# A change to a kernel

A Trainium2 kernel in raw Bass. Each change is traced through the code before it is run; then its result is given, and at the end why.

## The inputs

From the reference program:

~~~python
kernel_name = 'mk_gnn_resnorm_d2_gnn_r8_65d094'
~~~

The reference program's inputs, by name, type and shape:

~~~text
x: float32 [12500, 32]
src: int32 [400000]
dst: int32 [400000]
edge_attr_3: float32 [400000, 3]
edge_attr_4: float32 [400000, 4]
edge_weight: float32 [400000]
L0_gnn_W1: float32 [64, 64]
L0_gnn_b1: float32 [64]
L0_gnn_W2: float32 [64, 128]
L0_gnn_b2: float32 [128]
L0_gnn_W3: float32 [128, 64]
L0_gnn_b3: float32 [64]
L0_gnn_W4: float32 [64, 32]
L0_gnn_b4: float32 [32]
L1_gnn_w1: float32 [1, 64]
L1_gnn_b1: float32 [64]
L1_gnn_w2: float32 [64, 384]
L1_gnn_b2: float32 [384]
~~~

## The kernel

This version passes the check below. Parts that the changes do not touch are left out, as marked.

~~~python
import concourse.bass as bass
from concourse import mybir
from contextlib import ExitStack
from math import factorial, pi, sqrt
FP32 = mybir.dt.float32
I32 = mybir.dt.int32
U32 = mybir.dt.uint32
ALU = mybir.AluOpType
ACT = mybir.ActivationFunctionType
AX = mybir.AxisListType
NODES, EDGES = 12500, 400000
D, H, H2 = 32, 64, 128
MUL, RH = 8, 64
P = 128
TILES = EDGES // P
GT = 5
GE = GT * P
GROUPS = TILES // GT
W = 64
U = 5
BLOCKS = GROUPS // U
NQ, NC = 125, 100
RQ = TILES // NQ
# ... lines 24 to 29 stand in the diff
N1 = sqrt(4 * pi) * sqrt(3.0) / sqrt(MUL + MUL * 3)
Y0 = 0.5 / sqrt(pi)
C1 = sqrt(3.0 / (4.0 * pi))
C2A = 0.5 * sqrt(15.0 / pi)
A00 = N0 * Y0
A01 = N0 * C1 / sqrt(3.0)
A10 = N1 * C1 / sqrt(3.0)
A110 = N1 * Y0 / sqrt(3.0)
A111 = N1 * C1 / sqrt(6.0)
A2 = N1 * C2A / sqrt(10.0)
def spread(ap, axis, n):
    ap = ap.unsqueeze(axis)
    shape = list(ap.shape)
    shape[axis] = n
    return ap.broadcast_to(shape)
def turns(eng, lag):
    peeled = 2 if lag else 1
    for b in range(peeled):
        for k in range(U):
            yield b, k
    with eng.Fori(peeled, BLOCKS) as b:
        for k in range(U):
            yield b, k
    for k in range(lag):
        yield BLOCKS, k
def live(b, k, lag):
    return not isinstance(b, int) or 0 <= b * U + k - lag < GROUPS
def slot(k, lag):
    return (k - lag) % U
def wait_groups(eng, sem, sweep, count, per_group=1):
    if not isinstance(count, int) or count > 0:
        eng.wait_ge(sem, (sweep * GROUPS + count) * per_group)
def wait_slot(eng, sem, sweep, b, k, lag, dmas=1):
    rounds = b + (k - lag) // U + 1
    if not isinstance(rounds, int) or rounds > 0:
        eng.wait_ge(sem[slot(k, lag)], (sweep * BLOCKS + rounds) * (16 * dmas))
def build(nc, t, out):
    ctx = ExitStack()
    with ctx:
        def sb(c, name, shape, dt=FP32):
            return c.enter_context(nc.sbuf_tensor(name, shape, dt))
        def pb(c, name):
            return c.enter_context(nc.psum_tensor(name, [128, 512], FP32))
        def sem(name):
            return ctx.enter_context(nc.semaphore(name))
        a_table = nc.dram_tensor("a_table", [PADN, H], FP32, kind="Internal").ap()
        b_table = nc.dram_tensor("b_table", [NODES, H], FP32, kind="Internal").ap()
        x1_table = nc.dram_tensor("x1_table", [NODES, D], FP32, kind="Internal").ap()
        base_dram = nc.dram_tensor("base_dram", [1, GROUPS], FP32, kind="Internal").ap()
        span_dram = nc.dram_tensor("span_dram", [1, NQ], FP32, kind="Internal").ap()
        ident = sb(ctx, "ident", [P, P])
        iota_row = sb(ctx, "iota_row", [P, W])
        iota_col = sb(ctx, "iota_col", [P, 1])
        eps_col = sb(ctx, "eps_col", [P, 1])
        dst_rel = sb(ctx, "dst_rel", [P, TILES])
        src_f = sb(ctx, "src_f", [P, TILES])
        x_nodes = sb(ctx, "x_nodes", [NQ, NC * D])
        base_bc = sb(ctx, "base_bc", [P, GROUPS])
        base_col = sb(ctx, "base_col", [W, GROUPS])
        base_i = sb(ctx, "base_i", [1, GROUPS], I32)
        sweeps_i = sb(ctx, "sweeps_i", [P, 1], I32)
        moved = sb(ctx, "moved", [P, 1])
        w2_sb = sb(ctx, "w2_sb", [H, H2])
        w3_sb = sb(ctx, "w3_sb", [H2, H])
        w4_sb = sb(ctx, "w4_sb", [H + 1, D + 1])
        b2_col = sb(ctx, "b2_col", [H2, 1])
        b3_bc = sb(ctx, "b3_bc", [P, H])
# ... lines 97 to 104 stand in the diff
        dve_setup = sem("dve_setup")
        memo = {"v": 0}
        def link(ins):
            memo["v"] += 1
            ins.then_inc(link_v, 1)
            nc.vector.wait_ge(link_v, memo["v"])
        setup = ExitStack()
        with setup:
            rows_i = sb(setup, "rows_i", [NQ, RQ * P], I32)
            rows_f = sb(setup, "rows_f", [NQ, RQ * P])
            rows2_i = sb(setup, "rows2_i", [NQ, RQ * P], I32)
            rows2_f = rows2_i[:, :].bitcast(FP32)
            ab = sb(setup, "ab", [NQ, 2, NC * H])
            x_t = sb(setup, "x_t", [D, 2, 4 * NQ])
            w1_top = sb(setup, "w1_top", [D, H])
            w1_ab = sb(setup, "w1_ab", [D, 2 * H])
            b1_bc = sb(setup, "b1_bc", [P, H])
            r_raw = sb(setup, "r_raw", [RH + 1, 384])
            zero = sb(setup, "zero", [W, H])
# ... lines 124 to 129 left out
            iota_i = sb(setup, "iota_i", [P, W], I32)
            iotc_i = sb(setup, "iotc_i", [P, 1], I32)
            ps = [pb(setup, f"ps_setup{i}") for i in range(4)]
# ... lines 133 to 151 left out
            with nc.Block() as block:
                @block.sync
                def _(sp):
# ... lines 155 to 157 left out
                    for dst, src in (
                        (w1_top[:, :], t["L0_gnn_W1"][0:D, :]),
                        (w1_ab[:, H:2 * H], t["L0_gnn_W1"][D:2 * D, :]),
                        (w2_sb[:, :], t["L0_gnn_W2"]),
                        (w3_sb[:, :], t["L0_gnn_W3"]),
                        (w4_sb[0:H, 0:D], t["L0_gnn_W4"]),
                        (w4_sb[H:H + 1, 0:D], t["L0_gnn_b4"].rearrange("(a n) -> a n", a=1)),
# ... lines 165 to 167 left out
                        (r_raw[0:RH, :], t["L1_gnn_w2"]),
                        (r_raw[RH:RH + 1, :], t["L1_gnn_b2"].rearrange("(a n) -> a n", a=1)),
                    ):
                        sp.dma_start(dst, src).then_inc(weights_in, 16)
                    sp.dma_start(rows2_i[:, :], t["src"].rearrange("(q n) -> q n", q=NQ)).then_inc(src_in, 16)
                    sp.wait_ge(gmin_ready, 1)
                    sp.wait_ge(span_ready, 1)
                    sp.dma_start(base_dram.rearrange("a (q k) -> (a q) k", q=NQ), gmin[:, :]).then_inc(base_out, 16)
                    sp.dma_start(span_dram.rearrange("a (q k) -> (a q) k", q=NQ), span[:, :]).then_inc(base_out, 16)
                    sp.wait_ge(base_out, 32)
                    sp.dma_start(base_bc[:, :], base_dram.broadcast_to([P, GROUPS])).then_inc(base_in, 16)
                    sp.dma_start(span_row[:, :], span_dram.broadcast_to([P, NQ])).then_inc(base_in, 16)
                    sp.wait_ge(ab_copied, NB4)
                    sp.dma_start(a_table[0:NODES, :].rearrange("(q c) h -> q (c h)", q=NQ), ab[:, 0, :]).then_inc(tables_out, 16)
                    sp.dma_start(b_table.rearrange("(q c) h -> q (c h)", q=NQ), ab[:, 1, :]).then_inc(tables_out, 16)
                    sp.dma_start(a_table[NODES:PADN, :], zero[:, :]).then_inc(tables_out, 16)
                    sp.wait_ge(tables_out, 48)
# ... lines 185 to 195 stand in the diff
                    act.dma_start(b3_bc[:, :], spread(t["L0_gnn_b3"], 0, P)).then_inc(loaded, 16)
                    act.wait_ge(src_in, 16)
                    nc.scalar.activation(rows2_f, rows2_i[:, :], ACT.Copy).then_inc(src_ready, 1)
                    for b in range(NB4):
                        act.wait_ge(xt_made, b + 1)
                        if b >= 2:
                            act.wait_ge(ab_made, b - 1)
                        nc.scalar.copy(x_t[:, b % 2, :], ps[b % 2][0:D, 0:4 * NQ]).then_inc(xt_copied, 1)
                @block.vector
                def _(dve):
                    nc.vector.memset(w4_sb[:, :], 0.0).then_inc(link_v, 1)
                    memo["v"] += 1
                    dve.wait_ge(link_v, memo["v"])
                    nc.vector.memset(w4_sb[H:H + 1, D:D + 1], 1.0).then_inc(fills, 4)
                    nc.vector.memset(r_w1[:, :], 0.0).then_inc(fills, 1)
                    nc.vector.memset(r_b1[:, :], 1.0).then_inc(fills, 1)
                    nc.vector.memset(zero[:, :], 0.0).then_inc(fills, 1)
                    nc.vector.memset(eps_col[:, :], EPS).then_inc(fills, 1)
                    dve.wait_ge(setup_ids, 3)
                    nc.vector.tensor_copy(iota_row[:, :], iota_i[:, :])
# ... lines 216 to 219 left out
                    nc.vector.tensor_reduce(gmin[:, :], groups, AX.X, ALU.min).then_inc(gmin_ready, 1)
                    link(nc.vector.tensor_reduce(gmax[:, :], groups, AX.X, ALU.max))
                    dve.wait_ge(gmin_ready, 1)
                    link(nc.vector.tensor_tensor(gmax[:, :], gmax[:, :], gmin[:, :], ALU.subtract))
                    nc.vector.tensor_reduce(span[:, :], gmax[:, :], AX.X, ALU.max).then_inc(span_ready, 1)
# ... lines 225 to 227 left out
                    vec = r_w2[:, 256:384].rearrange("h (u t v) -> h u t v", u=8, t=2)
# ... lines 229 to 232 left out
                    link(nc.vector.tensor_scalar(rt, k3[:, :, :, 2], -A2 / 3.0, None, ALU.mult))
                    nc.vector.tensor_scalar(mix[:, 0, :, 0, :], flat(2), A10, None, ALU.mult)
                    nc.vector.tensor_scalar(mix[:, 0, :, 1, :], k3[:, :, :, 2], A2, None, ALU.mult)
                    nc.vector.tensor_scalar(mix[:, 1, :, 0, :], flat(0), A00, None, ALU.mult)
                    nc.vector.tensor_scalar(mix[:, 1, :, 1, :], flat(1), A01, None, ALU.mult)
                    nc.vector.scalar_tensor_tensor(out=vec[:, :, 0, :], in0=k3[:, :, :, 0], scalar=A110, in1=rt,
                                                   op0=ALU.mult, op1=ALU.add)
                    link(nc.vector.tensor_scalar(vec[:, :, 1, :], k3[:, :, :, 1], A111, None, ALU.mult))
                    dve.wait_ge(base_in, 32)
                    link(nc.vector.tensor_copy(base_i[:, :], base_bc[0:1, :]))
                    nc.vector.tensor_scalar(base_col[:, :], base_bc[0:W, :], iota_col[0:W, :], None, ALU.add)
                    link(nc.vector.tensor_reduce(span_row[:, 0:1], span_row[:, :], AX.X, ALU.max))
                    link(nc.vector.tensor_copy(span_i[:, :], span_row[:, 0:1]))
                    link(nc.vector.tensor_scalar(span_i[:, :], span_i[:, :], 6, None, ALU.logical_shift_right))
                    link(nc.vector.tensor_scalar(sweeps_i[:, :], span_i[:, :], 1, None, ALU.add))
                    link(nc.vector.tensor_scalar(moved[:, :], sweeps_i[:, :], float(W), None, ALU.mult))
                    dve.wait_ge(loaded, 32)
                    bias4 = spread(b1_bc[0:NQ, :], 1, 4)
                    for b in range(NB4):
                        dve.wait_ge(ab_made, b + 1)
                        pv = ps[2 + b % 2][0:NQ, :].rearrange("q (c z h) -> q c z h", c=4, z=2)
                        av = ab[:, :, b * 4 * H:(b + 1) * 4 * H].rearrange("q z (c h) -> q z c h", c=4)
                        nc.vector.tensor_tensor(av[:, 0], pv[:, :, 0, :], bias4, ALU.add)
                        nc.vector.tensor_copy(av[:, 1], pv[:, :, 1, :]).then_inc(ab_copied, 1)
                    for b in range(2 * 7):
                        n = min(4, RQ - 4 * (b % 7))
                        dve.wait_ge(idx_tr, b + 1)
                        target = (dst_rel, src_f)[b // 7][:, :].rearrange("p (q k) -> p k q", k=RQ)
                        nc.vector.tensor_copy(target[:, 4 * (b % 7):4 * (b % 7) + n, :],
                                              ps[b % 2][:, 0:n * NQ].rearrange("p (k q) -> p k q", k=n)).then_inc(idx_copied, 1)
                    dve.wait_ge(idx_copied, 14)
                    rel = dst_rel[:, :].rearrange("p (g j) -> p g j", j=GT)
                    link(nc.vector.tensor_tensor(rel, rel, spread(base_bc[:, :], 2, GT),
                                                 ALU.subtract))
                @block.tensor
                def _(pe):
# ... lines 269 to 271 left out
                    def columns(b):
# ... lines 273 to 275 left out
                        for j in range(4):
                            last = nc.tensor.matmul(ps[2 + b % 2][0:NQ, j * 2 * H:(j + 1) * 2 * H],
                                                    x_t[:, b % 2, j * NQ:(j + 1) * NQ], w1_ab[:, :], start=True, stop=True)
                        last.then_inc(ab_made, 1)
                    for b in range(NB4):
                        if b >= 2:
                            pe.wait_ge(xt_copied, b - 1)
                        for j in range(4):
                            c = 4 * b + j
                            last = nc.tensor.transpose(ps[b % 2][0:D, j * NQ:(j + 1) * NQ],
                                                       x_nodes[:, c * D:(c + 1) * D], ident[0:NQ, 0:NQ])
                        last.then_inc(xt_made, 1)
# ... lines 288 to 293 left out
                    for b in range(2 * 7):
# ... lines 295 to 297 left out
                        for j in range(min(4, RQ - 4 * (b % 7))):
                            k = 4 * (b % 7) + j
                            last = nc.tensor.transpose(ps[b % 2][:, j * NQ:(j + 1) * NQ], rows[:, k * P:(k + 1) * P],
                                                       ident[0:NQ, 0:NQ])
                        last.then_inc(idx_tr, 1)
        acc = sb(ctx, "acc", [H + 1, PADN])
        gathers_begun = sem("gathers_begun")
        def move_windows(dve, swept):
            nc.vector.tensor_scalar(dst_rel[:, :], dst_rel[:, :], float(-W), None, ALU.add)
            nc.vector.tensor_scalar(base_col[:, :], base_col[:, :], float(W), None, ALU.add)
            nc.vector.tensor_scalar(base_i[:, :], base_i[:, :], W, NODES, ALU.add, ALU.min).then_inc(swept, 1)
        l0 = ExitStack()
        with l0:
            dst_t = sb(l0, "dst_t", [W, U, GE], I32)
            a_win = sb(l0, "a_win", [W, U, H])
            b_rows = sb(l0, "b_rows", [P, U, GT, H])
            pick_t = sb(l0, "pick_t", [W, U, GE])
            pick = sb(l0, "pick", [P, U, GT, W])
# ... lines 316 to 319 left out
            ps_h1 = [pb(l0, "ps_h1a"), pb(l0, "ps_h1b")]
            ps_h2 = [pb(l0, "ps_h2a"), pb(l0, "ps_h2b")]
            ps_h3 = pb(l0, "ps_h3")
            ps_sum = pb(l0, "ps_sum0")
# ... lines 324 to 328 left out
            pick_made = sem("pick_made")
# ... lines 330 to 336 left out
            sum_made = sem("sum_made")
            sum_added = sem("sum_added")
# ... lines 339 to 341 left out
            with nc.Block() as block:
                @block.sync
                def _(sp):
                    dst_rows = t["dst"].unsqueeze(0)
                    sweeps = sp.value_load(sweeps_i[0:1, 0:1], min_val=1, max_val=256)
                    with sp.Fori(0, sweeps) as s:
                        sp.wait_ge(swept, s + 1)
                        for b, k in turns(sp, 0):
                            g = b * U + k
                            wait_groups(sp, pick_t_made, s, g - U + 1)
                            sp.dma_start(dst_t[:, k, :], dst_rows[:, bass.ds(g * GE, GE)].broadcast_to([W, GE]))\
                                .then_inc(dst_t_in[k], 16)
                            wait_groups(sp, h1_made, s, g - U + 1)
                            base = sp.value_load(base_i[0:1, bass.ds(g, 1)], min_val=0, max_val=NODES)
                            sp.dma_start(a_win[:, k, :], a_table[bass.ds(base, W), :]).then_inc(a_win_in[k], 16)
                @block.gpsimd
                def _(pool):
                    sweeps = pool.value_load(sweeps_i[0:1, 0:1], min_val=1, max_val=256)
                    with pool.Fori(0, sweeps) as s:
                        pool.wait_ge(swept, s + 1)
                        for b, k in turns(pool, 0):
# ... lines 363 to 366 left out
                            for j in range(GT):
                                nc.gpsimd.indirect_dma_start(
                                    out=b_rows[:, k, j, :], out_offset=None, in_=b_table,
                                    in_offset=bass.IndirectOffsetOnAxis(ap=idx[:, k, j:j + 1], axis=0),
                                ).then_inc(b_rows_in[k], 16)
                @block.scalar
                def _(act):
                    sweeps = act.value_load(sweeps_i[0:1, 0:1], min_val=1, max_val=256)
                    with act.Fori(0, sweeps) as s:
                        act.wait_ge(swept, s + 1)
                        for b, k in turns(act, 4):
                            g = b * U + k
                            if live(b, k, 0):
                                wait_slot(act, b_rows_in, s, b - 1, k, 0, GT)
                                nc.scalar.activation(idx[:, k, :], src_f[:, bass.ds(g * GT, GT)], ACT.Copy).then_inc(idx_ready, 1)
                            if live(b, k, 2):
                                z = slot(k, 2)
                                wait_groups(act, h1_made, s, g - 2 + 1)
                                wait_groups(act, h2_made, s, g - 2 - U + 1)
                                for (lo, hi), ps in zip(halves, ps_h1):
                                    last = nc.scalar.activation(h1[:, z, lo * P:hi * P], ps[0:H, 0:(hi - lo) * P], ACT.Relu)
                                last.then_inc(h1_relu, 1)
                            if live(b, k, 3):
                                z = slot(k, 3)
                                wait_groups(act, h2_made, s, g - 3 + 1)
                                wait_groups(act, h3_made, s, g - 3 - U + 1)
                                for (lo, hi), ps in zip(halves, ps_h2):
                                    last = nc.scalar.activation(h2[:, z, lo * P:hi * P], ps[:, 0:(hi - lo) * P], ACT.Relu,
                                                                bias=b2_col[:, :])
                                last.then_inc(h2_relu, 1)
                            if live(b, k, 4):
                                z = slot(k, 4)
                                wait_groups(act, h3_biased, s, g - 4 + 1)
                                wait_groups(act, sum_made, s, g - 4 - U + 1)
# ... lines 401 to 403 left out
                def _(pe):
                    sweeps = pe.value_load(sweeps_i[0:1, 0:1], min_val=1, max_val=256)
                    with pe.Fori(0, sweeps) as s:
                        pe.wait_ge(swept, s + 1)
                        for b, k in turns(pe, 3):
                            g = b * U + k
                            if live(b, k, 0):
# ... lines 411 to 414 left out
                                for (lo, hi), ps in zip(halves, ps_h1):
                                    for j in range(lo, hi):
                                        nc.tensor.matmul(ps[0:H, (j - lo) * P:(j - lo + 1) * P], b_rows[:, k, j, :],
                                                         ident[:, :], start=(j == lo), stop=False)
                                    last = nc.tensor.matmul(ps[0:H, 0:(hi - lo) * P], a_win[:, k, :], pick_t[:, k, lo * P:hi * P],
                                                            start=False, stop=True)
                                last.then_inc(h1_made, 1)
                            if live(b, k, 1):
                                z = slot(k, 1)
                                wait_groups(pe, h1_relu, s, g - 1 + 1)
                                wait_groups(pe, h2_relu, s, g - 1)
                                for (lo, hi), ps in zip(halves, ps_h2):
                                    last = nc.tensor.matmul(ps[:, 0:(hi - lo) * P], w2_sb[:, :], h1[:, z, lo * P:hi * P],
                                                            start=True, stop=True)
                                last.then_inc(h2_made, 1)
                            if live(b, k, 2):
                                z = slot(k, 2)
                                wait_groups(pe, h2_relu, s, g - 2 + 1)
                                wait_groups(pe, h3_biased, s, g - 2)
                                for j in range(GT):
                                    last = nc.tensor.matmul(ps_h3[:, j * H:(j + 1) * H], h2[:, z, j * P:(j + 1) * P], w3_sb[:, :],
                                                            start=True, stop=True)
                                last.then_inc(h3_made, 1)
                            if live(b, k, 3):
                                z = slot(k, 3)
                                wait_groups(pe, h3_relu, s, g - 3 + 1)
                                wait_groups(pe, pick_made, s, g - 3 + 1)
                                wait_groups(pe, sum_added, s, g - 3)
                                if isinstance(b, int) and b == 0:
                                    pe.wait_ge(cleared, 2)
                                for j in range(GT):
                                    last = nc.tensor.matmul(ps_sum[0:H + 1, 0:W], h3[:, z, j, :], pick[:, z, j, :],
                                                            start=(j == 0), stop=(j == GT - 1))
                                last.then_inc(sum_made, 1)
                @block.vector
                def _(dve):
# ... lines 451 to 454 left out
                    sweeps = dve.value_load(sweeps_i[0:1, 0:1], min_val=1, max_val=256)
                    with dve.Fori(0, sweeps) as s:
                        dve.wait_ge(swept, s + 1)
                        for b, k in turns(dve, 4):
                            g = b * U + k
                            if live(b, k, 0):
                                wait_slot(dve, dst_t_in, s, b, k, 0)
                                wait_groups(dve, h1_made, s, g - U + 1)
                                nc.vector.tensor_scalar(pick_t[:, k, :], dst_t[:, k, :], base_col[:, bass.ds(g, 1)], None,
                                                        ALU.is_equal).then_inc(pick_t_made, 1)
                                wait_groups(dve, sum_made, s, g - U + 1)
                                nc.vector.tensor_tensor(pick[:, k], spread(dst_rel[:, bass.ds(g * GT, GT)], 2, W),
                                                        spread(iota_row[:, :], 1, GT), ALU.is_equal).then_inc(pick_made, 1)
                            if live(b, k, 3):
                                z = slot(k, 3)
                                wait_groups(dve, h3_made, s, g - 3 + 1)
                                wait_groups(dve, h3_relu, s, g - 3 - U + 1)
                                nc.vector.tensor_tensor(h3_raw[:, z, :].rearrange("p (j h) -> p j h", j=GT),
                                                        ps_h3[:, 0:GT * H].rearrange("p (j h) -> p j h", j=GT),
                                                        spread(b3_bc[:, :], 1, GT), ALU.add).then_inc(h3_biased, 1)
                            if live(b, k, 4):
                                base = dve.value_load(base_i[0:1, bass.ds(g - 4, 1)], min_val=0, max_val=NODES)
                                wait_groups(dve, sum_made, s, g - 4 + 1)
                                wait_groups(dve, sum_added, s, g - 4)
                                nc.vector.tensor_tensor(acc[:, bass.ds(base, W)], acc[:, bass.ds(base, W)],
                                                        ps_sum[0:H + 1, 0:W], ALU.add).then_inc(sum_added, 1)
                        wait_groups(dve, sum_added, s, GROUPS)
                        move_windows(dve, swept)
        def node_step(last):
            step = ExitStack()
            n_out = D if last else D + 1
            tag = "1" if last else "0"
            chunks = [(c, min(15, NC - c)) for c in range(0, NC, 15)]
            with step:
                y = sb(step, "y" + tag, [NQ, NC, n_out])
                sq = sb(step, "sq" + tag, [NQ, NC, D])
                stat = sb(step, "stat" + tag, [NQ, 4, NC])
                ps = [pb(step, f"ps_node{tag}{i}") for i in range(2)]
# ... lines 493 to 498 left out
                with nc.Block() as block:
                    @block.tensor
                    def _(pe):
                        for n, (c0, cn) in enumerate(chunks):
                            if n >= 2:
                                pe.wait_ge(out_copied, n - 1)
                            for c in range(c0, c0 + cn):
                                lo = (c - c0) * n_out
                                if last:
                                    mm = nc.tensor.matmul(ps[n % 2][0:NQ, lo:lo + n_out], acc[0:D, c:NODES:NC],
                                                          ident[0:D, 0:D], start=True, stop=True)
                                else:
                                    mm = nc.tensor.matmul(ps[n % 2][0:NQ, lo:lo + n_out], acc[:, c:NODES:NC],
                                                          w4_sb[:, :], start=True, stop=True)
                            mm.then_inc(out_made, 1)
                    @block.scalar
                    def _(act):
                        act.wait_ge(spread_made, 1)
                        nc.scalar.activation(stat[:, 2, :], stat[:, 1, :], ACT.Sqrt, bias=eps_col[0:NQ, :], scale=1.0 / D)\
                            .then_inc(root_made, 1)
                    @block.vector
                    def _(dve):
                        for n, (c0, cn) in enumerate(chunks):
                            dve.wait_ge(out_made, n + 1)
                            nc.vector.tensor_copy(y[:, c0:c0 + cn, :], ps[n % 2][0:NQ, 0:cn * n_out].rearrange("q (c d) -> q c d", c=cn))\
                                .then_inc(out_copied, 1)
                        dve.wait_ge(out_copied, len(chunks))
                        yd = y[:, :, 0:D]
                        xv = x_nodes[:, :].rearrange("q (c d) -> q c d", c=NC)
                        if not last:
                            link(nc.vector.tensor_scalar(stat[:, 0, :], y[:, :, D], 1.0, None, ALU.max))
                            link(nc.vector.reciprocal(stat[:, 3, :], stat[:, 0, :]))
                            link(nc.vector.tensor_tensor(yd, yd, spread(stat[:, 3, :], 2, D), ALU.mult))
                        link(nc.vector.tensor_tensor(yd, yd, xv, ALU.add))
                        link(nc.vector.tensor_reduce(stat[:, 0, :], yd, AX.X, ALU.add))
                        link(nc.vector.tensor_scalar(stat[:, 0, :], stat[:, 0, :], 1.0 / D, None, ALU.mult))
                        link(nc.vector.tensor_tensor(yd, yd, spread(stat[:, 0, :], 2, D), ALU.subtract))
                        link(nc.vector.tensor_tensor(sq[:, :, :], yd, yd, ALU.mult))
                        nc.vector.tensor_reduce(stat[:, 1, :], sq[:, :, :], AX.X, ALU.add).then_inc(spread_made, 1)
                        dve.wait_ge(root_made, 1)
                        link(nc.vector.reciprocal(stat[:, 3, :], stat[:, 2, :]))
                        nc.vector.tensor_tensor(xv, yd, spread(stat[:, 3, :], 2, D), ALU.mult).then_inc(normed, 1)
                    @block.sync
                    def _(sp):
                        target = out if last else x1_table
# ... lines 544 to 547 left out
        unit = sb(ctx, "unit", [P, 3, TILES])
        prep = ExitStack()
        with prep:
# ... lines 551 to 553 left out
            ps = [pb(prep, f"ps_unit{i}") for i in range(2)]
# ... lines 555 to 562 left out
            with nc.Block() as block:
# ... lines 564 to 568 left out
                def _(pe):
                    pe.wait_ge(attr_in, 16)
                    for m, (n, c, k0, kn) in enumerate(turns_n):
                        if m >= 2:
                            pe.wait_ge(axis_copied, m - 1)
                        for k in range(k0, k0 + kn):
                            last = nc.tensor.transpose(ps[m % 2][:, (k - k0) * NQ:(k - k0 + 1) * NQ], attr_rows[:, k, :, c],
                                                       ident[0:NQ, 0:NQ])
                        last.then_inc(axis_turned, 1)
# ... lines 578 to 582 left out
                def _(dve):
                    nc.vector.memset(acc[0:D, :], 0.0)
                    nc.vector.tensor_scalar(dst_rel[:, :], dst_rel[:, :], moved[:, 0:1], None, ALU.add)
                    nc.vector.tensor_copy(base_i[:, :], base_bc[0:1, :])
                    for m, (n, c, k0, kn) in enumerate(turns_n):
                        dve.wait_ge(axis_turned, m + 1)
                        nc.vector.tensor_copy(unit[:, n, :].rearrange("p (q k) -> p k q", k=RQ)[:, k0:k0 + kn, :],
                                              ps[m % 2][:, 0:kn * NQ].rearrange("p (k q) -> p k q", k=kn)).then_inc(axis_copied, 1)
                    dve.wait_ge(axis_copied, len(turns_n))
                    nc.vector.tensor_tensor(norm[:, :], unit[:, 0, :], unit[:, 0, :], ALU.mult)
                    link(nc.vector.tensor_tensor(part[:, :], unit[:, 1, :], unit[:, 1, :], ALU.mult))
                    link(nc.vector.tensor_tensor(norm[:, :], norm[:, :], part[:, :], ALU.add))
                    link(nc.vector.tensor_tensor(part[:, :], unit[:, 2, :], unit[:, 2, :], ALU.mult))
                    nc.vector.tensor_tensor(norm[:, :], norm[:, :], part[:, :], ALU.add).then_inc(squares_made, 1)
                    dve.wait_ge(norm_made, 1)
                    link(nc.vector.reciprocal(norm[:, :], norm[:, :]))
                    link(nc.vector.tensor_tensor(unit[:, :, :], unit[:, :, :], spread(norm[:, :], 1, 3), ALU.mult))
        l1 = ExitStack()
        with l1:
            hid = sb(l1, "hid", [RH + 1, U, GE])
            f_rows = sb(l1, "f_rows", [P, U, GT, D])
            pick = sb(l1, "pick1", [P, U, GT, W])
            n5 = sb(l1, "n5", [P, U, GT, 5])
            f5 = sb(l1, "f5", [P, U, GT, 5, MUL])
            mix_in = sb(l1, "mix_in", [P, U, GT, 2, MUL])
# ... lines 608 to 618 stand in the diff
            hid_made = sem("hid_made")
            n5_made = sem("n5_made")
            f_copied = sem("f_copied")
            r_made = sem("r_made")
            r_used = sem("r_used")
            pick_made = sem("pick_made1")
            dots_made = sem("dots_made")
# ... lines 626 to 634 stand in the diff
            def wait_tile(eng, sem, sweep, g, j):
                if not isinstance(g, int) or g >= 0:
                    eng.wait_ge(sem, (sweep * GROUPS + g) * GT + (j + 1))
            with nc.Block() as block:
                @block.sync
                def _(sp):
                    weights = t["edge_weight"].unsqueeze(0)
                    sweeps = sp.value_load(sweeps_i[0:1, 0:1], min_val=1, max_val=256)
                    with sp.Fori(0, sweeps) as s:
                        sp.wait_ge(swept, s + 1)
                        for b, k in turns(sp, 0):
                            g = b * U + k
                            wait_tile(sp, r_made, s, g - U, GT - 1)
                            sp.dma_start(hid[:, k, :], weights[:, bass.ds(g * GE, GE)].broadcast_to([RH + 1, GE]))\
                                .then_inc(weight_in[k], 16)
                @block.gpsimd
                def _(pool):
                    sweeps = pool.value_load(sweeps_i[0:1, 0:1], min_val=1, max_val=256)
                    with pool.Fori(0, sweeps) as s:
                        pool.wait_ge(swept, s + 1)
                        for b, k in turns(pool, 0):
                            g = b * U + k
                            wait_groups(pool, idx_ready, s, g + 1)
                            wait_groups(pool, f_copied, s, g - U + 1)
                            pool.sem_inc(gathers_begun, 1)
                            for j in range(GT):
                                nc.gpsimd.indirect_dma_start(
                                    out=f_rows[:, k, j, :], out_offset=None, in_=x1_table,
                                    in_offset=bass.IndirectOffsetOnAxis(ap=idx[:, k, j:j + 1], axis=0),
                                ).then_inc(f_rows_in[k], 16)
                @block.scalar
                def _(act):
# ... lines 667 to 673 stand in the diff
                                nc.scalar.activation(idx[:, k, :], src_f[:, bass.ds(g * GT, GT)], ACT.Copy).then_inc(idx_ready, 1)
# ... lines 675 to 727 stand in the diff
                                                        spread(n5[:, k, :, 0:3], 2, MUL), ALU.mult).then_inc(dots_made, 1)
# ... lines 729 to 767 stand in the diff
_INS = ["x", "src", "dst", "edge_attr_3", "edge_weight", "L0_gnn_W1", "L0_gnn_b1", "L0_gnn_W2", "L0_gnn_b2",
        "L0_gnn_W3", "L0_gnn_b3", "L0_gnn_W4", "L0_gnn_b4", "L1_gnn_w1", "L1_gnn_b1", "L1_gnn_w2", "L1_gnn_b2"]
def kernel(**inputs):
    import numpy as _np
    import concourse.bacc as _bacc
    from concourse import mybir as _mybir
    from concourse.bass_utils import run_bass_kernel_spmd as _run
    nc = _bacc.Bacc("TRN2", target_bir_lowering=False, num_devices=1)
    arrays, tensors = {}, {}
    for name in _INS:
        a = _np.ascontiguousarray(inputs[name])
        arrays[f"in_{name}_dram"] = a
        tensors[name] = nc.dram_tensor(f"in_{name}_dram", a.shape, _mybir.dt.from_np(a.dtype), kind="ExternalInput").ap()
    out = nc.dram_tensor("out_dram", (NODES, D), FP32, kind="ExternalOutput").ap()
    build(nc, tensors, out)
    r = _run(nc, [arrays], core_ids=[0])
    return r.results[0]["out_dram"]
~~~

## The check

Each version is built for the chip and then run in the instruction-level simulator with its race detector on. The run must end, and the outputs must be finite and agree with the reference within bounds. A version can fail by a data race, a semaphore race, a deadlock, NaN or inf, wrong values, a read of memory that it has not written, or a refusal by the build. The simulator fills memory that was never written with NaN and refuses most reads of bytes that still belong to an earlier tile.

## Change 1, to the kernel above

~~~diff
--- before.py
+++ after.py
@@ -24,6 +24,8 @@
 GQ = GROUPS // NQ
 PADN = NODES + W
 SPLIT = 3
+CH = D * 16 // P
+TILE_LAG = 3
 EPS = 1e-5
 assert TILES * P == EDGES and GROUPS * GT == TILES and BLOCKS * U == GROUPS and NQ * NC == NODES
 N0 = sqrt(4 * pi) / sqrt(MUL * 2)
@@ -97,8 +99,10 @@
         r_w1 = sb(ctx, "r_w1", [RH + 1, 1])
         r_b1 = sb(ctx, "r_b1", [RH + 1, 1])
         r_w2 = sb(ctx, "r_w2", [RH + 1, 384])
+        sum16 = sb(ctx, "sum16", [P, CH, D])
         idx = sb(ctx, "idx", [P, U, GT], U32)
         setup_ids = sem("setup_ids")
+        sum16_step = sem("sum16_step")
         loaded = sem("loaded")
         link_v = sem("link_v")
         pe_setup = sem("pe_setup")
@@ -185,11 +189,18 @@
                 @block.gpsimd
                 def _(pool):
                     nc.gpsimd.memset(ident[:, :], 0.0).then_inc(setup_ids, 1)
+                    nc.gpsimd.memset(sum16[:, :, :], 1.0).then_inc(sum16_step, 1)
                     nc.gpsimd.iota(iota_i[:, :], pattern=[[1, W]], base=0, channel_multiplier=0).then_inc(setup_ids, 1)
                     nc.gpsimd.iota(iotc_i[:, :], pattern=[[0, 1]], base=0, channel_multiplier=1).then_inc(setup_ids, 1)
                     pool.wait_ge(setup_ids, 3)
                     nc.gpsimd.affine_select(out=ident[:, :], in_=ident[:, :], compare_op=ALU.not_equal, fill=1.0,
                                             base=0, pattern=[[-1, P]], channel_multiplier=1).then_inc(setup_ids, 1)
+                    pool.wait_ge(sum16_step, 1)
+                    nc.gpsimd.affine_select(out=sum16[:, :, :], in_=sum16[:, :, :], compare_op=ALU.is_ge, fill=0.0,
+                                            base=0, pattern=[[P, CH], [-16, D]], channel_multiplier=1).then_inc(sum16_step, 1)
+                    pool.wait_ge(sum16_step, 2)
+                    nc.gpsimd.affine_select(out=sum16[:, :, :], in_=sum16[:, :, :], compare_op=ALU.is_ge, fill=0.0,
+                                            base=15, pattern=[[-P, CH], [16, D]], channel_multiplier=-1).then_inc(sum16_step, 1)
                 @block.scalar
                 def _(act):
                     act.dma_start(b1_bc[:, :], spread(t["L0_gnn_b1"], 0, P)).then_inc(loaded, 16)
@@ -608,11 +619,15 @@
             vec_in = sb(l1, "vec_in", [P, U, GT, 3, 2, MUL])
             dots = sb(l1, "dots", [P, GT, MUL, 3])
             cross = sb(l1, "cross", [P, 2, GT, 3, MUL])
-            prods = sb(l1, "prods", [P, GT, 40, 16])
-            sums = sb(l1, "sums", [P, U, GT, 40])
-            along = sb(l1, "along", [P, GT, MUL, 3])
+            prods = sb(l1, "prods", [P, GT, 40 * 16])
+            along_sum = sb(l1, "along_sum", [P, GT, MUL])
+            along = sb(l1, "along", [P, U, GT, D])
+            node_prods = sb(l1, "node_prods", [P, U, CH, W])
             ps_r = [pb(l1, f"ps_r{j}") for j in range(GT)]
+            ps_np = [pb(l1, "ps_np0"), pb(l1, "ps_np1")]
             ps_sum = pb(l1, "ps_sum1")
+            np_place = [(ps_np[0], 0), (ps_np[1], 0), (ps_np[0], 1), (ps_np[1], 0), (ps_np[1], 1)]
+            np_place = [ps[:, h * CH * W:(h + 1) * CH * W] for ps, h in np_place]
             weight_in = [sem(f"weight_in{u}") for u in range(U)]
             f_rows_in = [sem(f"f_rows_in{u}") for u in range(U)]
             idx_ready = sem("idx_ready1")
@@ -626,9 +641,11 @@
             cross_made = sem("cross_made")
             mix_made = sem("mix_made")
             vec_made = sem("vec_made")
-            sums_made = sem("sums_made")
+            along_summed = sem("along_summed")
             along_made = sem("along_made")
-            msg_made = sem("msg_made")
+            np_made = sem("np_made")
+            np_copied = sem("np_copied")
+            padded = sem("padded")
             sum_made = sem("sum_made1")
             sum_added = sem("sum_added1")
             swept = sem("swept1")
@@ -667,7 +684,7 @@
                     sweeps = act.value_load(sweeps_i[0:1, 0:1], min_val=1, max_val=256)
                     with act.Fori(0, sweeps) as s:
                         act.wait_ge(swept, s + 1)
-                        for b, k in turns(act, 2):
+                        for b, k in turns(act, 4):
                             g = b * U + k
                             if live(b, k, 0):
                                 wait_slot(act, f_rows_in, s, b - 1, k, 0, GT)
@@ -675,53 +692,105 @@
                                 wait_slot(act, weight_in, s, b, k, 0)
                                 nc.scalar.activation(hid[:, k, :], hid[:, k, :], ACT.Relu, bias=r_b1[:, :], scale=r_w1[:, :])\
                                     .then_inc(hid_made, 1)
-                                wait_groups(act, msg_made, s, g - U + 1)
+                                wait_groups(act, along_made, s, g - U + 1)
                                 nv = unit[:, :, bass.ds(g * GT, GT)].rearrange("p o j -> p j o")
                                 nc.scalar.copy(n5[:, k, :, 0:3], nv)
                                 nc.scalar.copy(n5[:, k, :, 3:5], nv[:, :, 0:2]).then_inc(n5_made, 1)
                             if live(b, k, 2):
                                 z = slot(k, 2)
                                 wait_slot(act, f_rows_in, s, b, k, 2, GT)
-                                wait_groups(act, msg_made, s, g - 2 - U + 1)
+                                wait_tile(act, r_used, s, g - 2 - U, GT - 1)
                                 f1 = f_rows[:, z, :, MUL:D].rearrange("p j (v o) -> p j o v", v=MUL)
                                 nc.scalar.copy(mix_in[:, z, :, 0, :], f_rows[:, z, :, 0:MUL])
                                 nc.scalar.copy(f5[:, z, :, 0:3, :], f1)
                                 nc.scalar.copy(f5[:, z, :, 3:5, :], f1[:, :, 0:2, :])
                                 nc.scalar.copy(vec_in[:, z, :, :, 0, :], f1).then_inc(f_copied, 1)
+                            if live(b, k, 4):
+                                z = slot(k, 4)
+                                wait_tile(act, np_made, s, g - 4, GT - 1)
+                                wait_groups(act, sum_made, s, g - 4 - U + 1)
+                                nc.scalar.copy(node_prods[:, z].rearrange("p c w -> p (c w)"), np_place[z]).then_inc(np_copied, 1)
                 @block.tensor
                 def _(pe):
                     sweeps = pe.value_load(sweeps_i[0:1, 0:1], min_val=1, max_val=256)
+                    def sum_products(s, b, k, lag, j):
+                        z = slot(k, lag)
+                        g = b * U + k - lag
+                        wait_tile(pe, r_used, s, g, j)
+                        if j == 0:
+                            wait_groups(pe, pick_made, s, g + 1)
+                            wait_groups(pe, np_copied, s, g - 1)
+                        for c in range(CH):
+                            mm = nc.tensor.matmul(np_place[z][:, c * W:(c + 1) * W], prods[:, j, (c + 1) * P:(c + 2) * P],
+                                                  pick[:, z, j, :], start=(j == 0 and c == 0),
+                                                  stop=(j == GT - 1 and c == CH - 1))
+                        mm.then_inc(np_made, 1)
                     with pe.Fori(0, sweeps) as s:
                         pe.wait_ge(swept, s + 1)
-                        for b, k in turns(pe, 1):
+                        for b, k in turns(pe, 2):
                             g = b * U + k
                             if live(b, k, 0):
                                 wait_groups(pe, hid_made, s, g + 1)
-                                for j in range(GT):
+                            for j in range(GT):
+                                if live(b, k, 0):
                                     wait_tile(pe, r_used, s, g - 1, j)
                                     nc.tensor.matmul(ps_r[j][:, 0:384], hid[:, k, j * P:(j + 1) * P], r_w2[:, :],
                                                      start=True, stop=True).then_inc(r_made, 1)
-                            if live(b, k, 1):
-                                z = slot(k, 1)
-                                wait_groups(pe, msg_made, s, g - 1 + 1)
-                                wait_groups(pe, pick_made, s, g - 1 + 1)
-                                wait_groups(pe, sum_added, s, g - 1)
+                                behind = 1 if j < TILE_LAG else 0
+                                if live(b, k, behind):
+                                    sum_products(s, b, k, behind, (j - TILE_LAG) % GT)
+                            if live(b, k, 2):
+                                z = slot(k, 2)
+                                wait_groups(pe, np_copied, s, g - 2 + 1)
+                                wait_groups(pe, along_made, s, g - 2 + 1)
+                                wait_groups(pe, sum_added, s, g - 2)
+                                if isinstance(b, int) and b < 2:
+                                    pe.wait_ge(padded, 1)
+                                for c in range(CH):
+                                    nc.tensor.matmul(ps_sum[0:D, 0:W], sum16[:, c, :], node_prods[:, z, c, :],
+                                                     start=(c == 0), stop=False)
                                 for j in range(GT):
-                                    last = nc.tensor.matmul(ps_sum[0:D, 0:W], sums[:, z, j, 8:40], pick[:, z, j, :],
-                                                            start=(j == 0), stop=(j == GT - 1))
+                                    last = nc.tensor.matmul(ps_sum[0:D, 0:W], along[:, z, j, :], pick[:, z, j, :],
+                                                            start=False, stop=(j == GT - 1))
                                 last.then_inc(sum_made, 1)
                 @block.vector
                 def _(dve):
+                    nc.vector.memset(along[:, :, :, 0:MUL], 0.0).then_inc(padded, 1)
                     dve.sem_inc(swept, 1)
                     sweeps = dve.value_load(sweeps_i[0:1, 0:1], min_val=1, max_val=256)
                     with dve.Fori(0, sweeps) as s:
                         dve.wait_ge(swept, s + 1)
-                        for b, k in turns(dve, 1):
-                            g = b * U + k
+                        for b, k in turns(dve, 4):
+                            g = b * U + k
+                            def products(j):
+                                if not live(b, k, 1):
+                                    return
+                                z = slot(k, 1)
+                                if j == 0:
+                                    wait_groups(dve, mix_made, s, g - 1 + 1)
+                                    wait_groups(dve, vec_made, s, g - 1 + 1)
+                                    wait_groups(dve, along_summed, s, g - 1)
+                                wait_tile(dve, r_made, s, g - 1, j)
+                                wait_tile(dve, np_made, s, g - 2, j)
+                                nc.vector.tensor_tensor(
+                                    prods[:, j, 0:256].rearrange("p (r s) -> p r s", s=16),
+                                    ps_r[j][:, 0:256].rearrange("p (r s) -> p r s", s=16),
+                                    spread(mix_in[:, z, j].rearrange("p s v -> p (s v)"), 1, 16), ALU.mult)
+                                nc.vector.tensor_tensor(
+                                    prods[:, j, 256:640].rearrange("p (u o s) -> p u o s", u=MUL, o=3),
+                                    spread(ps_r[j][:, 256:384].rearrange("p (u s) -> p u s", u=MUL), 2, 3),
+                                    spread(vec_in[:, z, j].rearrange("p o t v -> p o (t v)"), 1, MUL), ALU.mult)\
+                                    .then_inc(r_used, 1)
+                            products(0)
+                            if live(b, k, 2):
+                                z = slot(k, 2)
+                                wait_groups(dve, along_summed, s, g - 2 + 1)
+                                wait_groups(dve, sum_made, s, g - 2 - U + 1)
+                                nc.vector.tensor_tensor(along[:, z, :, MUL:D].rearrange("p j (u o) -> p j u o", o=3),
+                                                        spread(along_sum[:, :, :], 3, 3), spread(n5[:, z, :, 0:3], 2, MUL),
+                                                        ALU.mult).then_inc(along_made, 1)
+                            products(1)
                             if live(b, k, 0):
-                                wait_groups(dve, sum_made, s, g - U + 1)
-                                nc.vector.tensor_tensor(pick[:, k], spread(dst_rel[:, bass.ds(g * GT, GT)], 2, W),
-                                                        spread(iota_row[:, :], 1, GT), ALU.is_equal).then_inc(pick_made, 1)
                                 wait_groups(dve, n5_made, s, g + 1)
                                 wait_groups(dve, f_copied, s, g + 1)
                                 nc.vector.tensor_tensor(dots[:, :, :, :], f5[:, k, :, 0:3, :].rearrange("p j o v -> p j v o"),
@@ -729,39 +798,29 @@
                                 nc.vector.tensor_tensor(cross[:, 0], f5[:, k, :, 2:5, :], spread(n5[:, k, :, 1:4], 3, MUL), ALU.mult)
                                 nc.vector.tensor_tensor(cross[:, 1], f5[:, k, :, 1:4, :], spread(n5[:, k, :, 2:5], 3, MUL), ALU.mult)\
                                     .then_inc(cross_made, 1)
+                            products(2)
+                            if live(b, k, 0):
                                 wait_groups(dve, dots_made, s, g + 1)
                                 nc.vector.tensor_reduce(mix_in[:, k, :, 1, :], dots[:, :, :, :], AX.X, ALU.add).then_inc(mix_made, 1)
+                            products(3)
+                            if live(b, k, 0):
                                 wait_groups(dve, cross_made, s, g + 1)
                                 nc.vector.tensor_tensor(vec_in[:, k, :, :, 1, :], cross[:, 0], cross[:, 1], ALU.subtract).then_inc(vec_made, 1)
+                                wait_groups(dve, sum_made, s, g - U + 1)
+                                nc.vector.tensor_tensor(pick[:, k], spread(dst_rel[:, bass.ds(g * GT, GT)], 2, W),
+                                                        spread(iota_row[:, :], 1, GT), ALU.is_equal).then_inc(pick_made, 1)
+                            products(4)
                             if live(b, k, 1):
-                                base = dve.value_load(base_i[0:1, bass.ds(g - 1, 1)], min_val=0, max_val=NODES)
-                                wait_groups(dve, sum_made, s, g - 1 + 1)
-                                wait_groups(dve, sum_added, s, g - 1)
+                                wait_tile(dve, r_used, s, g - 1, GT - 1)
+                                nc.vector.tensor_reduce(along_sum[:, :, :],
+                                                        prods[:, :, 0:P].rearrange("p j (r s) -> p j r s", s=16), AX.X, ALU.add)\
+                                    .then_inc(along_summed, 1)
+                            if live(b, k, 4):
+                                base = dve.value_load(base_i[0:1, bass.ds(g - 4, 1)], min_val=0, max_val=NODES)
+                                wait_groups(dve, sum_made, s, g - 4 + 1)
+                                wait_groups(dve, sum_added, s, g - 4)
                                 nc.vector.tensor_tensor(acc[0:D, bass.ds(base, W)], acc[0:D, bass.ds(base, W)],
                                                         ps_sum[0:D, 0:W], ALU.add).then_inc(sum_added, 1)
-                            if live(b, k, 0):
-                                wait_groups(dve, mix_made, s, g + 1)
-                                wait_groups(dve, vec_made, s, g + 1)
-                                for j in range(GT):
-                                    wait_tile(dve, r_made, s, g, j)
-                                    nc.vector.tensor_tensor(
-                                        prods[:, j, 0:16, :], ps_r[j][:, 0:256].rearrange("p (r s) -> p r s", r=16),
-                                        spread(mix_in[:, k, j].rearrange("p s v -> p (s v)"), 1, 16), ALU.mult)
-                                    nc.vector.tensor_tensor(
-                                        prods[:, j, 16:40, :].rearrange("p (u o) s -> p u o s", u=MUL),
-                                        spread(ps_r[j][:, 256:384].rearrange("p (u s) -> p u s", u=MUL), 2, 3),
-                                        spread(vec_in[:, k, j].rearrange("p o t v -> p o (t v)"), 1, MUL), ALU.mult)\
-                                        .then_inc(r_used, 1)
-                                wait_tile(dve, r_used, s, g, GT - 1)
-                                nc.vector.tensor_reduce(sums[:, k].rearrange("p j r -> p (j r)"),
-                                                        prods[:, :, :, :].rearrange("p j r s -> p (j r) s"), AX.X, ALU.add)\
-                                    .then_inc(sums_made, 1)
-                                wait_groups(dve, sums_made, s, g + 1)
-                                nc.vector.tensor_tensor(along[:, :, :, :], spread(sums[:, k, :, 0:MUL], 3, 3),
-                                                        spread(n5[:, k, :, 0:3], 2, MUL), ALU.mult).then_inc(along_made, 1)
-                                wait_groups(dve, along_made, s, g + 1)
-                                vec = sums[:, k, :, 16:40].rearrange("p j (u o) -> p j u o", u=MUL)
-                                nc.vector.tensor_tensor(vec, vec, along[:, :, :, :], ALU.add).then_inc(msg_made, 1)
                         wait_groups(dve, sum_added, s, GROUPS)
                         move_windows(dve, swept)
         node_step(True)
~~~

### Trace

1. Hunks in order.
- Constants: `CH = 32*16//128 = 4`, `TILE_LAG = 3`.
- New SBUF `sum16` [128,4,32] and semaphore `sum16_step`.
- Pool setup: a memset of `sum16` and two `affine_select`.
- l1 buffers: `prods` [128,5,640], `along_sum`, `along` [128,5,5,32], `node_prods` [128,5,4,64]; PSUM `ps_np0`, `ps_np1`; `np_place` maps five slots to bank halves.
- Semaphores `along_summed`, `np_made`, `np_copied`, `padded` replace `sums_made`, `msg_made`.
- ACT: lag 4, two waits changed, a copy `np_place[z]` to `node_prods`.
- PE: `sum_products` interleaved with the `ps_r` matmuls; the `ps_sum` group at lag 2.
- DVE: lag 4; `products(j)` at lag 1, `along` at lag 2, `acc` at lag 4.

2. Space and operands. PSUM holds 5 `ps_r`, 2 `ps_np` and `ps_sum1`: 8 banks of 8. Each `np_place` half is 256 fp32 columns. SBUF grows by 5120 B (`node_prods`), about 2900 B (`along`), 160 B and 512 B, less 4000 B for `sums`: under 5 KiB, and the total cannot be formed. The Pool ops touch only SBUF, each behind `sum16_step`. ACT may read PSUM. Each DVE op has at most one PSUM input.

3. `sum16` values. The first select keeps p + 128c − 16d ≥ 0. The second keeps 15 − p − 128c + 16d ≥ 0. The result is 1 where (128c+p)//16 = d. Chunk c covers `prods` columns 128(c+1) to 128(c+2), rows r = 8..39, which matches the old `sums[..., 8:40]`. `along[..., MUL:D]` lands on d = 8..31, which are rows 16..39, as before. Columns 0:8 are zeroed and signalled by `padded`, which PE waits on while `b < 2`; the first lag-2 trip is b=0, k=2. The arithmetic agrees with the old version.

4. PSUM bank sharing. The slots are z0 (A,0), z1 (B,0), z2 (A,1), z3 (B,0), z4 (B,1), so consecutive banks run A, B, A, B, B, A. At j=0 of group G, PE has `wait_groups(pe, np_copied, s, g - 1)`, so copies of groups up to G−2 are done. Can ACT still be reading group G−1 from the bank that G writes? For z3 then z4, both are in bank B, and nothing on PE forces the copy of G−1 before G's j=0 writes. The ACT order has to be followed.

5. PE order at turn g. For j=0..2 it issues `ps_r[j]` of g, then `sum_products` of group g−1, tiles 2, 3, 4. For j=3, 4 it issues tiles 0, 1 of group g. So tile 0 of group G comes in turn G, after the last tile of G−1, and before the lag-2 block, which waits only for `np_copied` ≥ g−1.

6. ACT order. The copy of group G−1 is at ACT turn G+3 and waits for `np_made` of G−1's tile 4, which arrives in PE turn G at j=2. Does ACT reach turn G+3 early enough, and is there a cycle?
- Lag 0 at ACT turn t waits for `along_made` ≥ t−4 (group t−5, DVE turn t−3).
- Lag 2 waits for the `f_rows` of t−2. Those need `idx_ready` and `f_copied` of t−7.
- DVE turn T makes `dots` for group T and needs `f_copied` of T, from ACT turn T+2.
- `products` of G run at DVE turn G+1. `products(0)` needs `r_made` (G,0) and `np_made` (G−1,0).

7. PE against DVE. PE turn G issues `ps_r[0]` of G after `r_used` (G−1,0), then tile (G−1,2), which needs `products(2)` of G−1 at DVE turn G. `products(2)` needs `r_made` (G−1,2) from PE turn G−1, so it is available. Tile (G−1,4) needs `products(4)` at DVE turn G. Before that DVE needs `f_copied` of G (ACT turn G+2), which follows ACT turn G+1's copy of group G−3, finished in PE turn G−2. Tile (G,0) at j=3 needs `products(0)` at DVE turn G+1. That follows the `acc` add of G−4 in DVE turn G, whose `sum_made` comes from PE turn G−2. It also needs `np_copied` of G−2 at ACT turn G+2, whose `np_made` came in PE turn G−1. The lag-2 block at PE turn G waits for `sum_added` of G−3 (DVE turn G+1, its end). That needs `products(4)` of G, hence `r_made` (G,4), issued earlier in this turn, and `np_made` (G−1,4), also earlier. DVE turn G+1 also needs `f_copied` of G+1 at ACT turn G+3 lag 2, which needs `along_made` of G−2 (DVE turn G) and comes before the lag-4 copy. The `pick` wait on `sum_made` of G−4 is met. No cycle appears.

8. The bank B pair, G=4 (z4) and G−1=3 (z3).
- ACT reads `ps_np1[:, 0:256]` at turn 7, after `np_made` ≥ 20.
- PE writes `ps_np1[:, 256:512]` for tile (4,0) in turn 4. Its waits are `r_used` ≥ 21, `pick_made` ≥ 5 and `np_copied` ≥ 3, which covers groups 0..2 only.
- `r_used` (4,0) comes from DVE turn 5's `products(0)`. That depends on `mix_made` and `vec_made` of 4, so on `f_copied` of 4 at ACT turn 6, which precedes the turn-7 copy.
- Tile (4,1) needs `products(1)`, which comes before DVE waits on `f_copied` of 5, so it has no link either.
- Tile (4,2) needs `products(2)` at DVE turn 5, after `f_copied` ≥ 6. That is ACT turn 7's lag-2 block, issued just before the copy, so the copy is still not covered. It is covered for (4,2) anyway by the lag-2 wait `np_copied` ≥ 3 in turn 4? That count covers group 2 only, so it is not.
- In the other direction, the ACT copy waits only on `np_made` ≥ 20, independent of tile (4,0).

The PE writes and the ACT read of bank B, on all 128 partitions, have no order. The Trainium skill, "PSUM — Partial Sum Buffer", states that two engines on one bank and quadrant collide even at disjoint columns, and that guards must go by bank. This is a bank conflict, repeated every block.

9. Remaining places.
- Slot reuse z1 to z3, same bytes: group 3's j=0 waits for `np_copied` ≥ 2, which covers group 1.
- z4 to next z1 are two groups apart, covered by the same wait.
- Accumulation bits: `start` on (G,0,c=0) clears the bank after G−1's last matmul, since matmuls run in program order. Chunks c=1..3 find their bits clear and overwrite.
- `prods[:, j]` reuse waits on `np_made` (g−2, j), and columns 0:128 wait on `along_summed`.
- `along_sum` is read at DVE turn G+2 and rewritten at that turn's end. The rewrite waits on `r_used` of later DVE ops, which places it behind the read.
- `pick[:, k]`, `along[:, z]` and `node_prods[:, z]` rewrites wait on `sum_made` of the slot's earlier group.
- `mix_in` and `vec_in` rewrites wait on `r_used` of tile 4.
- Tail turns: `live` stops each stage at group 624.

10. Weighing. The values, bank count and wait graph close. The fault left is the unordered ACT read of group 3 against PE writes of group 4 in `ps_np1`. It is first met in block 0 of layer 1 and is absent from the semaphore graph on every schedule. The doubt is whether the detector works per bank or only per byte; by bytes alone the version would pass. The forecast is a PSUM bank conflict.

Verdict before the run: it fails with a data race (chance of passing: 27 in 100).

### Result

The version failed with a data race.

~~~text
PsumBankConflict: PSUM bank conflict (core 0): Activation READ(ps_np1) and the earlier PE WRITE(ps_np1) both use PSUM bank 6, partitions 0-31, and nothing orders them: the earlier instruction is PE instruction #12430 and engine Activation is only synchronized with PE instructions through #12421.
Prior Instruction I-4113 :  PE Matmult out=[dt.float32@ps_np1_set+384:[[512, 128], [1, 64]]] in=[dt.float32@pick1_set+1344:[[1600, 128], [1, 64]], dt.float32@prods_set+1024:[[3200, 128], [1, 128]]] start_tensor_calc=False stop_tensor_calc=False tile_size=(128, 128) tile_position=(0, 0) 
Current Instruction I-3508 : ACT TensorCopy wait:S[np_made]>=R[Activation_tmp_3505] out=[dt.float32@node_prods_set+768:[[1280, 128], [1, 256]]] in=[dt.float32@ps_np1_set:[[512, 128], [1, 256]]]  update:S[np_copied]++1
~~~

## Trying a fix

Step 8 found it: ACT's read is slot 3 (`node_prods` offset 768, `ps_np1` offset 0); PE's write at offset 384 is slot 4, tile 1, chunk 2. Five cyclic slots over two banks need one adjacent pair, so slot 4 must wait for slot 3's copy.

~~~diff
--- before.py
+++ after.py
@@ -720,5 +720,5 @@
                         if j == 0:
                             wait_groups(pe, pick_made, s, g + 1)
-                            wait_groups(pe, np_copied, s, g - 1)
+                            wait_groups(pe, np_copied, s, g if z == U - 1 else g - 1)
                         for c in range(CH):
                             mm = nc.tensor.matmul(np_place[z][:, c * W:(c + 1) * W], prods[:, j, (c + 1) * P:(c + 2) * P],
~~~

For slot 4, PE waits until group g-1 is copied before its first write to `ps_np1`; other slots follow a group in the other bank. The risk is deadlock. The awaited copy sits in ACT turn g+3, which needs `along_made` of g-2 and tile 4 of g-1. DVE turn g and the first three PE steps of turn g supply these without the blocked tile, so no cycle appears. A hidden second fault remains possible. Chance of passing: 88 in 100.

The patched version passed the check.

The run confirms that ordering slot 3's copy before slot 4's writes clears the conflict, and that the added wait does not deadlock; the patched version was not run on a chip. The patch cures the fault. It gives up, once in five groups, the overlap of PE's slot 4 products, and of whatever PE issues after them, with that copy. The other adjacent slots lie in different banks, and slots two or more groups apart that share a bank are covered by the wait `g - 1`, so no other place in `ps_np0` and `ps_np1` needs mending.

## Why change 1 failed

The rule is in the message and in the Trainium skill, "PSUM — Partial Sum Buffer": two engines on one bank and quadrant collide even at disjoint columns, with status 1004 and mostly wrong reads. Before the change ACT read no PSUM in layer 1, and DVE's reads of each `ps_r[j]` were guarded by `r_used` for that bank. A chip would be harmed where the two overlap in time (not run).

The trace in hindsight. Step 8 decided it, tile 1 included, which is the tile the message names.

Step 2, "about 2900 B (`along`)": the growth is 3200 − 480 = 2720 B, and the net is 4512 B. "Each behind `sum16_step`" holds for the two selects only; the memset of `sum16` waits for nothing. Step 5, the lag-2 block "waits only for `np_copied`": it also waits on `along_made`, `sum_added` and, while `b < 2`, `padded`; none covers the copy.

The doubt of step 10 is settled: for two engines in PSUM the detector works by bank and partitions.

To carry over. When a change packs several pipeline slots into halves of PSUM banks, list the bank of each consecutive slot, wrap-around included. Check that the writer's wait covers another engine's read of the previous slot in that bank and quadrant, not only of the same bytes.
